# A change to a kernel

A Trainium2 kernel in raw Bass. Each change is traced through the code before it is run; then its result is given, and at the end why.

## The inputs

The reference program's inputs, by name, type and shape:

~~~text
x: float32 [2, 96, 96, 96]
L0_conv_in_proj_w: float32 [384, 96]
L0_conv_off1_w: float32 [192, 192, 3, 3]
L0_conv_off1_b: float32 [192]
L0_conv_bn_gamma: float32 [192]
L0_conv_bn_beta: float32 [192]
L0_conv_bn_mean: float32 [192]
L0_conv_bn_var: float32 [192]
L0_conv_off2_w: float32 [2, 192, 1, 1]
L0_conv_x_proj_weight: float32 [4, 38, 192]
L0_conv_dt_projs_weight: float32 [4, 192, 6]
L0_conv_dt_projs_bias: float32 [4, 192]
L0_conv_A_logs: float32 [768, 16]
L0_conv_Ds: float32 [768]
L0_conv_ln_gamma: float32 [192]
L0_conv_ln_beta: float32 [192]
L0_conv_out_proj_w: float32 [96, 192]
L1_conv_norm_g: float32 [96]
L1_conv_norm_b: float32 [96]
L1_conv_gate_w1: float32 [24, 96]
L1_conv_gate_b1: float32 [24]
L1_conv_gate_w2: float32 [4, 24]
L1_conv_gate_b2: float32 [4]
L1_conv_in_proj_w: float32 [384, 96]
L1_conv_conv_w: float32 [192, 1, 4]
L1_conv_conv_b: float32 [192]
L1_conv_x_proj_w: float32 [38, 192]
L1_conv_dt_proj_w: float32 [192, 6]
L1_conv_dt_proj_b: float32 [192]
L1_conv_A_log: float32 [192, 16]
L1_conv_D: float32 [192]
L1_conv_out_proj_w: float32 [96, 192]
L2_conv_in_proj_w: float32 [384, 96]
L2_conv_conv_w: float32 [192, 1, 3, 3]
L2_conv_conv_b: float32 [192]
L2_conv_x_proj_w: float32 [4, 38, 192]
L2_conv_dt_w: float32 [4, 192, 6]
L2_conv_dt_b: float32 [4, 192]
L2_conv_A_logs: float32 [768, 16]
L2_conv_Ds: float32 [768]
L2_conv_gn_gamma: float32 [192]
L2_conv_gn_beta: float32 [192]
L2_conv_out_proj_w: float32 [96, 192]
L3_conv_in_proj_w: float32 [96, 384]
L3_conv_conv_w: float32 [192, 1, 3, 3]
L3_conv_conv_b: float32 [192]
L3_conv_x_proj_weight: float32 [4, 192, 38]
L3_conv_dt_proj_weight: float32 [4, 192, 6]
L3_conv_dt_proj_bias: float32 [4, 192]
L3_conv_A_log: float32 [192, 16]
L3_conv_D_skip: float32 [192]
L3_conv_ln_gamma: float32 [192]
L3_conv_ln_beta: float32 [192]
L3_conv_out_proj_w: float32 [192, 96]
~~~

## The kernel

This version passes the check below. Parts that the changes do not touch are left out, as marked.

~~~python
from contextlib import ExitStack
import numpy as np
import concourse.bass as bass
from concourse import mybir
F32 = mybir.dt.float32
BF16 = mybir.dt.bfloat16
U16 = mybir.dt.uint16
ALU = mybir.AluOpType
ACT = mybir.ActivationFunctionType
P = 128
IMAGES = 2
CH = 96
HID = 192
TILES = 3
STATES = 16
# ... lines 16 to 19 left out
L = SIDE * SIDE
# ... lines 21 to 26 left out
BC_ROWS = 2 * IMAGES * STATES
DBL_ROWS = BC_ROWS + IMAGES * RANK
PARTS = 3
ONE = 1
RESET_DELTA = 1.0e30
class Phase:
# ... lines 33 to 41 left out
    def sb(self, name, shape, dt=F32):
        return self.stack.enter_context(self.nc.sbuf_tensor(f"{self.name}_{name}", shape, dt))
    def ps(self, name, shape, dt=F32):
        return self.stack.enter_context(self.nc.psum_tensor(f"{self.name}_{name}", shape, dt))
    def sem(self, name):
        self.sems.append(self.stack.enter_context(self.nc.semaphore(f"{self.name}_{name}")))
        self.fresh.append(self.sems[-1])
        return self.sems[-1]
# ... lines 50 to 64 left out
SUB = CHUNK // 3
# ... lines 66 to 98 left out
        x, scale, bias, loaded, stats = group_norm_head(nc, ph, x_d, w)
# ... lines 100 to 107 left out
        eye = ph.sb("eye", [P, P])
# ... lines 109 to 231 left out
    scale = ph.sb("scale", [CH, IMAGES])
# ... lines 233 to 235 left out
    loaded = ph.sem("x_loaded")
# ... lines 237 to 286 left out
def project(nc, l, x_d, w, xs_d, z_d, normed):
    with Phase(nc, f"proj{l}") as ph:
# ... lines 289 to 311 left out
        with ph.block() as block:
# ... lines 313 to 332 left out
            def _(a):
                if normed:
                    a.wait_ge(loaded, 32 + ONE)
                with a.Fori(0, STEPS // 2) as i:
                    for j in range(2):
                        a.wait_ge(z_psum, i * 2 + j + ONE)
                        for b in range(IMAGES):
# ... lines 340 to 342 left out
                            else:
                                last = nc.scalar.activation(xn[:, j, b, :], src, ACT.Identity, bias=bias[:, b:b + 1],
                                                            scale=scale[:, b:b + 1])
# ... lines 346 to 371 left out
def conv_depthwise(nc, l, w, xs_d, u_d):
    with Phase(nc, f"conv{l}") as ph:
# ... lines 374 to 381 left out
        loaded = ph.sem("loaded")
# ... lines 383 to 386 left out
        with ph.block() as block:
# ... lines 388 to 404 left out
            def _(t):
                t.wait_ge(loaded, 16 * (2 + TILES) + ONE)
                t.wait_ge(edges, 2 + ONE)
                with t.Fori(0, STEPS // 2) as i:
                    for j in range(2):
                        t.wait_ge(u_stored[j], i * 16 + ONE)
                        for m in range(TILES):
                            for tap in range(TAPS):
                                dy, dx = divmod(tap, 3)
                                last = nc.tensor.matmul(psum[j][:, m, 0:N], taps[:, tap, m // 2, :],
                                                        grid[:, m, bass.ds(i * (2 * ROWS) + (j * ROWS + dy), ROWS), dx:dx + SIDE],
                                                        start=(tap == 0), stop=(tap == TAPS - 1))
                        last.then_inc(conv_done, 1)
            @block.scalar
            def _(a):
                a.wait_ge(loaded, 16 * (2 + TILES) + ONE)
                with a.Fori(0, STEPS // 2) as i:
                    for j in range(2):
                        a.wait_ge(conv_done, i * 2 + (j + 1) + ONE)
                        for m in range(TILES):
                            last = nc.scalar.activation(u_o[:, j, m, :], psum[j][:, m, 0:N], ACT.Silu, bias=bias[:, m:m + 1])
                        last.then_inc(u_ready, 1)
def conv_sampled(nc, w, xs_d, u_d):
    with Phase(nc, "conv0") as ph:
# ... lines 429 to 434 left out
        scale = ph.sb("scale", [P, TILES])
# ... lines 436 to 449 left out
        loaded = ph.sem("loaded")
# ... lines 451 to 457 left out
        spread = ph.sem("spread")
# ... lines 459 to 463 left out
        with ph.block() as block:
            @block.sync
            def _(sp):
# ... lines 467 to 470 left out
                with sp.Fori(0, STEPS // 2) as i:
# ... lines 472 to 477 left out
            def _(g):
                g.memset(grid[:, :, 0, :], 0.0).then_inc(edges, 1)
                g.memset(grid[:, :, PADDED - 1, :], 0.0).then_inc(edges, 1)
                with g.Fori(0, STEPS // 2) as i:
                    for j in range(2):
                        g.wait_ge(tanh_done, i * 2 + (j + 1) + ONE)
                        g.wait_ge(spread, i * 6 + 3 * j + ONE)
                        g.sem_inc(passed, 1)
                        g.tensor_scalar(frac[:, 1, :], frac[:, 0, :], 0.5, 0.5, ALU.mult, ALU.add).then_inc(frac_ready, 1)
            @block.tensor
            def _(t):
                t.wait_ge(loaded, 16 * 7 + ONE)
                t.wait_ge(edges, 2 + ONE)
                with t.Fori(0, STEPS // 2) as i:
                    for j in range(2):
                        t.wait_ge(gelu_done, i * 6 + 3 * j + ONE)
                        for m in range(TILES):
                            n = 0
                            for tap in range(TAPS):
                                dy, dx = divmod(tap, 3)
                                for src, blk in FEEDS[m]:
                                    last = nc.tensor.matmul(p_conv[:, m, 0:N], taps[:, tap, blk, :],
# ... lines 500 to 502 left out
                        last.then_inc(conv_done, 1)
                        t.wait_ge(gelu_done, i * 6 + (3 * j + 3) + ONE)
                        for m in range(TILES):
                            last = nc.tensor.matmul(p_off[:, 0:N], off_w[:, m, :], gel[:, m, :], start=(m == 0), stop=(m == 2))
                        last.then_inc(off_done, 1)
                        t.wait_ge(frac_ready, i * 2 + (j + 1) + ONE)
                        for m in range(TILES):
                            v = 3 * j + m
                            t.wait_ge(lerp, i * (6 * STEP) + max(v - 1, 0) * STEP + ONE)
                            for axis in range(2):
                                last = nc.tensor.matmul(p_frac[v % 2][:, axis, 0:N], off_sel[:, axis, m, :], frac[:, 1, :],
                                                        start=True, stop=True)
                            last.then_inc(spread, 1)
            @block.scalar
            def _(a):
# ... lines 518 to 521 left out
                with a.Fori(0, STEPS // 2) as i:
                    for j in range(2):
                        a.wait_ge(conv_done, i * 2 + (j + 1) + ONE)
                        a.wait_ge(off_done, i * 2 + j + ONE)
                        for m in range(TILES):
                            nc.scalar.activation(gel[:, m, :], p_conv[:, m, 0:N], ACT.Gelu, bias=shift[:, m:m + 1],
                                                 scale=scale[:, m:m + 1]).then_inc(gelu_done, 1)
# ... lines 529 to 532 left out
            def _(d):
                nc.vector.memset(eps[:], 1e-5).then_inc(consts, 1)
                d.wait_ge(consts, 2 + ONE)
                nc.vector.reciprocal(scale[:], tmp[:]).then_inc(consts, 1)
                d.wait_ge(consts, 3 + ONE)
                nc.vector.tensor_tensor(scale[:], scale[:], bn[:, 1, :], ALU.mult).then_inc(consts, 1)
                nc.vector.tensor_tensor(shift[:], bn[:, 0, :], bn[:, 3, :], ALU.subtract).then_inc(consts, 1)
                d.wait_ge(consts, 5 + ONE)
                nc.vector.tensor_tensor(tmp[:], shift[:], scale[:], ALU.mult).then_inc(consts, 1)
                d.wait_ge(consts, 6 + ONE)
                nc.vector.tensor_tensor(shift[:], tmp[:], bn[:, 2, :], ALU.add).then_inc(consts, 1)
                d.wait_ge(loaded, 16 * 7 + ONE)
                d.wait_ge(edges, 2 + ONE)
                with d.Fori(0, STEPS // 2) as i:
                    for j in range(2):
                        for m in range(TILES):
# ... lines 549 to 558 left out
                            d.wait_ge(spread, i * 6 + (v + 1) + ONE)
                            d.wait_ge(lerp, s + 1 + ONE)
                            nc.vector.tensor_tensor(top[:], diff[:, 0:ROWS, :], fx, ALU.mult).then_inc(lerp, 1)
                            nc.vector.tensor_tensor(bot[:], diff[:, 1:ROWS + 1, :], fx, ALU.mult).then_inc(lerp, 1)
                            d.wait_ge(lerp, s + 2 + ONE)
                            nc.vector.tensor_tensor(top[:], top[:], here, ALU.add).then_inc(lerp, 1)
                            d.wait_ge(lerp, s + 3 + ONE)
                            nc.vector.tensor_tensor(bot[:], bot[:], below, ALU.add).then_inc(lerp, 1)
# ... lines 567 to 569 left out
                            nc.vector.tensor_tensor(bot[:], bot[:], fy, ALU.mult).then_inc(lerp, 1)
                            d.wait_ge(lerp, s + 7 + ONE)
                            d.wait_ge(u_stored[j], i * 16 + ONE)
                            nc.vector.tensor_tensor(u_o[:, j, m, :].rearrange("p (r c) -> p r c", c=SIDE), bot[:], top[:],
                                                    ALU.add).then_inc(lerp, 1)
def prepare(nc, l, w, map_d, map_cols, delta_d, du_d, bc_d, useq_d):
    with Phase(nc, f"prep{l}") as ph:
        causal = l == 1
        DW = CHUNK
# ... lines 579 to 596 left out
        delta = ph.sb("delta", [P, 2, DW])
        du = ph.sb("du", [P, 2, DW])
# ... lines 599 to 602 left out
        loaded = ph.sem("loaded")
# ... lines 604 to 631 left out
        with ph.block() as block:
            @block.sync
            def _(sp):
# ... lines 635 to 642 left out
                with sp.Fori(0, DIRS * CHUNKS // 2) as i:
                    for j in range(2):
# ... lines 645 to 648 left out
                        for part, (buf, ready) in enumerate(((hi, hi_ready), (mid, mid_ready), (lo, lo_ready))):
                            sp.wait_ge(ready, i * 2 + (j + 1) + ONE)
                            sp.sem_inc(sp_passed, 1)
                            rows = IMAGES * STATES
# ... lines 653 to 655 left out
                        for m in range(TILES):
# ... lines 657 to 659 left out
                            sp.dma_start(du_d[:, m, bass.ds(at, DW)], du[:, v % 2, :]).then_inc(du_stored[v % 2], 16)
                            if l == 0:
                                sp.wait_ge(reset_done, i * 6 + (v + 1) + ONE)
                            sp.dma_start(delta_d[:, m, bass.ds(at, DW)], delta[:, v % 2, :]).then_inc(delta_stored[v % 2], 16)
# ... lines 664 to 670 left out
            def _(g):
                g.wait_ge(loaded, 16 * n_loads + ONE)
                for k in range(DIRS):
# ... lines 674 to 676 left out
                    with g.Fori(0, CHUNKS // 2) as i:
# ... lines 678 to 698 left out
            def _(t):
                t.wait_ge(loaded, 16 * n_loads + ONE)
                for k in range(DIRS):
                    with t.Fori(0, CHUNKS // 2) as i:
                        for j in range(2):
                            it = i * 2 + (k * CHUNKS + j)
                            if causal:
                                t.wait_ge(raw_ready, it * TILES + TILES + ONE)
                                t.wait_ge(halo_ready, it * 2 + (k + 2) + ONE)
                                for m in range(TILES):
                                    for n in range(3):
                                        q = m * 3 + n
                                        t.wait_ge(useq_ready, it * 9 + max(q - 1, 0) + ONE)
                                        for tap in range(SEQ_TAPS):
                                            last = nc.tensor.matmul(p_conv[:, (q + j) % 2, 0:SUB], taps[:, tap, m // 2, :],
                                                                    raw[:, m, n * SUB + tap:n * SUB + tap + SUB],
                                                                    start=(tap == 0), stop=(tap == SEQ_TAPS - 1))
                                        last.then_inc(conv_done, 1)
# ... lines 717 to 721 left out
                            for n in range(3):
                                for m in range(TILES):
                                    last = nc.tensor.matmul(p_dbl[:, n, 0:SUB], wx[:, k, m, :], useq[:, j, m, n * SUB:(n + 1) * SUB],
                                                            start=(m == 0), stop=(m == 2))
                            last.then_inc(dbl_done, 1)
                            t.wait_ge(dtv_ready, it + 1 + ONE)
                            for m in range(TILES):
                                t.wait_ge(delta_ready, it * 3 + m + ONE)
                                for n in range(3):
                                    last = nc.tensor.matmul(p_dt[:, n, 0:SUB], wdt[BC_ROWS:DBL_ROWS, k, m, :],
                                                            dtv[BC_ROWS:DBL_ROWS, n * SUB:(n + 1) * SUB], start=True, stop=True)
                                last.then_inc(dt_done, 1)
            @block.scalar
            def _(a):
                a.wait_ge(loaded, 16 * n_loads + ONE)
                for k in range(DIRS):
                    with a.Fori(0, CHUNKS // 2) as i:
                        for j in range(2):
# ... lines 740 to 750 left out
                            nc.scalar.activation(dtv[BC_ROWS:DBL_ROWS, :].rearrange("p (n s) -> p n s", n=3),
                                                 p_dbl[BC_ROWS:DBL_ROWS, :, 0:SUB], ACT.Copy).then_inc(dtv_ready, 1)
                            a.wait_ge(bc_stored, it * 96 + ONE)
                            a.wait_ge(lo_ready, it + ONE)
                            nc.scalar.activation(hi[:].rearrange("p (n s) -> p n s", n=3), p_dbl[0:BC_ROWS, :, 0:SUB],
                                                 ACT.Copy).then_inc(hi_ready, 1)
                            a.wait_ge(rest_ready, it + 1 + ONE)
                            nc.scalar.activation(mid[:], rest[:], ACT.Copy).then_inc(mid_ready, 1)
                            for m in range(TILES):
                                v = 3 * j + m
                                a.wait_ge(capped, it * 3 + (m + 1) + ONE)
                                nc.scalar.activation(sp_b[:, v % 2, :], sp_b[:, v % 2, :], ACT.Exp).then_inc(exp_done, 1)
# ... lines 763 to 765 left out
            def _(d):
                d.sem_inc(du_ready, DU_FREE)
                d.wait_ge(loaded, 16 * n_loads + ONE)
                for k in range(DIRS):
                    with d.Fori(0, CHUNKS // 2) as i:
                        for j in range(2):
# ... lines 772 to 777 left out
                            nc.vector.tensor_tensor(lo[:], rest[:], mid[:], ALU.subtract).then_inc(lo_ready, 1)
                            for m in range(TILES):
                                v = 3 * j + m
                                x3 = p_dt[:, :, 0:SUB]
                                b = dtb[:, k, m:m + 1]
                                d.wait_ge(dt_done, it * 3 + (m + 1) + ONE)
                                d.wait_ge(delta_ready, it * 3 + m + ONE)
                                nc.vector.tensor_scalar(sp_b[:, v % 2, :].rearrange("p (n s) -> p n s", n=3), x3, b, 40.0,
                                                        ALU.add, ALU.min).then_inc(capped, 1)
                                d.wait_ge(log_done, it * 3 + (m + 1) + ONE)
                                uses = i * 48 + (k * (CHUNKS // 2) * 48 + 16 * (v // 2))
                                d.wait_ge(delta_stored[v % 2], uses + ONE)
                                d.wait_ge(du_stored[v % 2], uses + ONE)
                                nc.vector.scalar_tensor_tensor(out=delta[:, v % 2, :].rearrange("p (n s) -> p n s", n=3), in0=x3,
                                                               scalar=b, in1=sp_b[:, v % 2, :].rearrange("p (n s) -> p n s", n=3),
                                                               op0=ALU.add, op1=ALU.max).then_inc(delta_ready, 1)
                                d.wait_ge(delta_ready, it * 3 + (m + 1) + ONE)
                                nc.vector.tensor_tensor(du[:, v % 2, :], delta[:, v % 2, :], useq[:, j, m, :],
                                                        ALU.mult).then_inc(du_ready, 1)
                                if l == 0:
                                    d.wait_ge(du_ready, it * 3 + (DU_FREE + m + 1) + ONE)
                                    nc.vector.memset(delta[:, v % 2, :].rearrange("p (w n) -> p w n", n=WINDOW)[:, :, 0:1],
                                                     RESET_DELTA).then_inc(reset_done, 1)
STEP_T = 1024
SCAN_CHUNKS = L // STEP_T
UNROLL = 3
# ... lines 804 to 813 stand in the diff
        H = T // 2
        a_all = ph.sb("a_all", [P, DIRS, UNITS])
        a_cur = ph.sb("a_cur", [P, UNITS])
        sel = ph.sb("sel", [PARTS * IMAGES * STATES, UNITS, P], BF16)
        eye = ph.sb("eye", [P, P])
        delta = ph.sb("delta", [P, UNROLL, TILES, T])
        du = ph.sb("du", [P, UNROLL, TILES, T])
        bc = ph.sb("bc", [PARTS * IMAGES * STATES, UNROLL, 2, T], BF16)
        da = ph.sb("da", [P, DA_SLOTS, T])
# ... lines 823 to 828 stand in the diff
        p_y = ph.ps("p_y", [P, T])
        consts = ph.sem("consts")
        a_ready = ph.sem("a_ready")
        loaded = [ph.sem(f"loaded{s}") for s in range(UNROLL)]
# ... lines 833 to 841 stand in the diff
        y_ready = ph.sem("y_ready")
        y_stored = ph.sem("y_stored")
# ... lines 844 to 857 stand in the diff
                sp.dma_start(a_all[:], w["alog"]).then_inc(consts, 16)
                sp.dma_start(sel[:].bitcast(U16), w["sel"]).then_inc(consts, 16)
                sp.dma_start(eye[:], w["eye"]).then_inc(consts, 16)
                def load(at, s):
                    sp.dma_start(delta[:, s], delta_d[:, :, bass.ds(at, T)]).then_inc(loaded[s], 16)
                    sp.dma_start(du[:, s], du_d[:, :, bass.ds(at, T)]).then_inc(loaded[s], 16)
                    sp.dma_start(bc[:, s], bc_d[:, :, bass.ds(at, T)].rearrange("t r n -> r t n")).then_inc(loaded[s], 16)
                def store(g, at):
                    sp.wait_ge(y_ready, g * TILES + TILES + ONE)
                    sp.dma_start(y_d[:, :, bass.ds(at, T)], y[:]).then_inc(y_stored, 16)
                for s in range(UNROLL):
                    load(s * T, s)
# ... lines 870 to 876 stand in the diff
                sp.wait_ge(y_stored, 16 * ALL + ONE)
            @block.gpsimd
            def _(g):
                with g.Fori(0, DIRS) as k:
                    g.wait_ge(scanned, k * (SCAN_CHUNKS * UNITS) + ONE)
                    g.wait_ge(state_ready, k * ((SCAN_CHUNKS + 1) * UNITS) + ONE)
                    g.sem_inc(passed, 1)
# ... lines 884 to 894 stand in the diff
                nc.scalar.activation(a_all[:], a_all[:], ACT.Exp).then_inc(a_ready, 1)
                with a.Fori(0, DIRS) as k:
                    a.wait_ge(a_ready, k + 1 + ONE)
                    a.wait_ge(da_ready, k * (SCAN_CHUNKS * UNITS) + ONE)
                    nc.scalar.activation(a_cur[:], a_all[:, bass.ds(k, 1), :].rearrange("p k u -> p (k u)"), ACT.Copy,
# ... lines 900 to 991 stand in the diff
        DW = CHUNK
        acc = ph.sb("acc", [P, 2, L])
        dskip = ph.sb("dskip", [P, TILES, DIRS])
        dsum = ph.sb("dsum", [P, TILES])
        y = ph.sb("y", [P, 2, DW])
        if gated:
            us = ph.sb("us", [P, 2, DW])
            gate = ph.sb("gate", [IMAGES * DIRS, L])
            gsel = ph.sb("gsel", [IMAGES * DIRS, DIRS, TILES, P])
            p_gate = [ph.ps(f"p_gate{j}", [P, 3, 512]) for j in range(2)]
        BN = 512
        NBN = L // BN
        if stat_d is not None:
            bn = ph.sb("bn", [P, NBN, 6])
            mv = ph.sb("mv", [P, TILES, 2])
        consts = ph.sem("consts")
        u_loaded = [ph.sem(f"u_loaded{m}") for m in range(TILES)]
        y_loaded = [ph.sem(f"y_loaded{j}") for j in range(2)]
        skip = ph.sem("skip")
        gated_y = ph.sem("gated_y")
        spread = ph.sem("spread")
        added = ph.sem("added")
        stats = ph.sem("stats")
        stored = [ph.sem(f"stored{m}") for m in range(TILES)]
        stat_stored = ph.sem("stat_stored")
# ... lines 1017 to 1020 left out
        with ph.block() as block:
            @block.sync
            def _(sp):
# ... lines 1024 to 1027 left out
                for m in range(TILES):
# ... lines 1029 to 1032 left out
                    with sp.Fori(0, PER // 2) as i:
# ... lines 1034 to 1048 left out
            if gated:
                @block.tensor
                def _(t):
                    t.wait_ge(consts, 48 + ONE)
                    for m in range(TILES):
                        for k in range(DIRS):
                            with t.Fori(0, CHUNKS // 2) as i:
                                for j in range(2):
# ... lines 1057 to 1059 left out
                                    for n in range(3):
# ... lines 1061 to 1071 left out
                                        last = nc.tensor.matmul(p_gate[j][:, n, 0:SUB], gsel[:, k, m, :], blk, start=True, stop=True)
                                    last.then_inc(spread, 1)
            @block.vector
            def _(d):
                d.sem_inc(added, 2 * PAIRS)
                d.wait_ge(consts, (48 if gated else 16) + ONE)
                nc.vector.tensor_reduce(dsum[:], dskip[:], mybir.AxisListType.X, ALU.add).then_inc(skip, 1)
                d.wait_ge(skip, 1 + ONE)
                for m in range(TILES):
# ... lines 1081 to 1085 left out
                    else:
                        d.wait_ge(u_loaded[m], 16 + ONE)
                        nc.vector.tensor_scalar(acc[:, m % 2, :], acc[:, m % 2, :], dsum[:, m:m + 1], None, ALU.mult).then_inc(skip, 1)
                    d.wait_ge(skip, m + 2 + ONE)
                    for k in range(DIRS):
                        with d.Fori(0, CHUNKS // 2) as i:
                            for j in range(2):
                                it = i * 2 + ((m * DIRS + k) * CHUNKS + j)
                                d.wait_ge(y_loaded[j], i * Y_LOADS + ((m * DIRS + k) * (CHUNKS // 2) + 1) * Y_LOADS + ONE)
                                if gated:
                                    nc.vector.scalar_tensor_tensor(out=y[:, j, :], in0=us[:, j, :], scalar=dskip[:, m, k:k + 1],
                                                                   in1=y[:, j, :], op0=ALU.mult, op1=ALU.add).then_inc(gated_y, 1)
                                    d.wait_ge(gated_y, it * 2 + 1 + ONE)
                                    d.wait_ge(spread, it + 1 + ONE)
# ... lines 1100 to 1103 left out
                                    nc.vector.tensor_tensor(y3, y3, g3, ALU.mult).then_inc(gated_y, 1)
                                    d.wait_ge(gated_y, it * 2 + 2 + ONE)
                                d.wait_ge(added, it * PAIRS + 2 * PAIRS + ONE)
                                for dst, src in walk_pairs(walks[k], i * 2 + j, grid, y[:, j, :]):
                                    nc.vector.tensor_tensor(dst, dst, src, ALU.add).then_inc(added, 1)
# ... lines 1109 to 1117 left out
def finish(nc, l, w, x_d, ym_d, z_d, stat_d, out_d):
    with Phase(nc, f"fin{l}") as ph:
# ... lines 1120 to 1143 left out
        loaded = [ph.sem(f"loaded{j}") for j in range(2)]
# ... lines 1145 to 1158 left out
        LOADS = 48
        with ph.block() as block:
            @block.sync
            def _(sp):
# ... lines 1163 to 1175 left out
                with sp.Fori(0, STEPS // 2 - 1) as i:
# ... lines 1177 to 1184 left out
            def _(t):
                t.wait_ge(consts, 16 * N_CONST + ONE)
                if stat_d is not None:
                    t.wait_ge(head, 3 + ONE)
                    for m in range(TILES):
                        for n, (src, blk) in enumerate(FEED_AVG[m]):
                            last = nc.tensor.matmul(p_a[:, m, 0:2], avg[:, blk, :], mv[:, src, :], start=(n == 0),
                                                    stop=(n == len(FEED_AVG[m]) - 1))
                    last.then_inc(head, 1)
                with t.Fori(0, STEPS // 2) as i:
                    for j in range(2):
                        it = i * 2 + j
                        if layer_norm:
                            t.wait_ge(loaded[j], i * LOADS + LOADS + ONE)
                            t.wait_ge(centred, it + ONE)
                            for m in range(TILES):
                                for n, (src, blk) in enumerate(FEED_AVG[m]):
                                    last = nc.tensor.matmul(p_a[:, m, 0:N], avg[:, blk, :], ym[:, j, src, :], start=(n == 0),
                                                            stop=(n == len(FEED_AVG[m]) - 1))
                            last.then_inc(mean_done, 1)
                            t.wait_ge(squared, it + 1 + ONE)
                            t.wait_ge(dev_done, it + ONE)
                            for m in range(TILES):
                                for n, (src, blk) in enumerate(FEED_AVG[m]):
                                    last = nc.tensor.matmul(p_b[:, m, 0:N], avg[:, blk, :], sq[:, src, :], start=(n == 0),
                                                            stop=(n == len(FEED_AVG[m]) - 1))
                            last.then_inc(var_done, 1)
                        t.wait_ge(gated, it + 1 + ONE)
                        t.wait_ge(out_ready, it + ONE)
                        for b in range(IMAGES):
                            nc.tensor.matmul(p_o[:, b, 0:N], wo[:, 0, :], t_[:, b, :], start=True, stop=False)
                            last = nc.tensor.matmul(p_o[:, b, 0:N], wo[:, 1 + b, :], t_[:, 2, :], start=False, stop=True)
                        last.then_inc(projected, 1)
            @block.scalar
            def _(a):
# ... lines 1220 to 1225 left out
                with a.Fori(0, STEPS // 2) as i:
                    for j in range(2):
                        it = i * 2 + j
                        if layer_norm:
# ... lines 1230 to 1236 left out
                            for m in range(TILES):
                                last = nc.scalar.activation(yc[:, m, :], yc[:, m, :], ACT.Identity, bias=gb[:, 1, m:m + 1],
                                                            scale=gb[:, 0, m:m + 1])
                                last.then_inc(affine, 1)
                        elif stat_d is not None:
                            a.wait_ge(loaded[j], i * LOADS + LOADS + ONE)
                            a.wait_ge(gated, it + ONE)
                            for m in range(TILES):
                                nc.scalar.activation(yc[:, m, :], ym[:, j, m, :], ACT.Identity, bias=sft[:, m:m + 1],
                                                     scale=scl[:, m:m + 1]).then_inc(affine, 1)
            @block.vector
            def _(d):
                nc.vector.memset(eps[:], 1e-6 if l == 2 else 1e-5).then_inc(head, 1)
                if stat_d is not None:
                    d.wait_ge(consts, 16 * N_CONST + ONE)
                    nc.vector.tensor_tensor(s1[:], mv[:, :, 0], mv[:, :, 0], ALU.mult).then_inc(head, 1)
                    d.wait_ge(head, 2 + ONE)
                    nc.vector.tensor_tensor(mv[:, :, 1], mv[:, :, 1], s1[:], ALU.add).then_inc(head, 1)
# ... lines 1255 to 1257 left out
                    nc.vector.tensor_tensor(s1[:], gmv[:, :, 0], gmv[:, :, 0], ALU.mult).then_inc(head, 1)
# ... lines 1259 to 1263 left out
                    nc.vector.tensor_tensor(scl[:], scl[:], gb[:, 0, :], ALU.mult).then_inc(head, 1)
                    d.wait_ge(head, 10 + ONE)
                    nc.vector.tensor_tensor(s1[:], scl[:], gmv[:, :, 0], ALU.mult).then_inc(head, 1)
                    d.wait_ge(head, 11 + ONE)
                    nc.vector.tensor_tensor(sft[:], gb[:, 1, :], s1[:], ALU.subtract).then_inc(head, 1)
                with d.Fori(0, STEPS // 2) as i:
                    for j in range(2):
                        it = i * 2 + j
                        d.wait_ge(loaded[j], i * LOADS + LOADS + ONE)
                        src = yc
                        if layer_norm:
# ... lines 1275 to 1280 left out
                            nc.vector.tensor_tensor(yc[:], yc[:], sq[:], ALU.mult).then_inc(normed, 1)
                            d.wait_ge(affine, i * 6 + (3 * j + 3) + ONE)
                            y_in = yc[:]
                        elif stat_d is not None:
# ... lines 1285 to 1289 left out
                        nc.vector.tensor_tensor(t_[:], y_in, z[:, j], ALU.mult).then_inc(gated, 1)
                        d.wait_ge(projected, it + 1 + ONE)
                        d.wait_ge(stored[j], i * 16 + ONE)
                        nc.vector.tensor_tensor(o[:, j], x[:, j], p_o[:, :, 0:N], ALU.add).then_inc(out_ready, 1)
def program(nc, w, x_in, x_out, layers):
    def dram(name, shape, dt=F32):
        return nc.dram_tensor(name, shape, dt, kind="Internal").ap()
# ... lines 1297 to 1301 left out
    bc_d = dram("bc_d", [2, PARTS * IMAGES * STATES, DIRS * L], BF16)
# ... lines 1303 to 1310 left out
    for n, l in enumerate(layers):
# ... lines 1312 to 1320 left out
        elif l != 1:
# ... lines 1322 to 1333 left out
    both = np.concatenate([v[HI], v[HI]], 0)
# ... lines 1335 to 1354 left out
def in_proj_layout(m):
    out = np.zeros((CH, 2, 3, P), np.float32)
    for half in range(2):
        part = m[:, half * HID:(half + 1) * HID]
        out[:, half, 0] = part[:, LO]
        out[:, half, 1, :HH] = part[:, HI]
        out[:, half, 2, HH:] = part[:, HI]
    return out
def x_proj_layout(m):
    out = np.zeros((P, DIRS, TILES, DBL_ROWS), np.float32)
    for k in range(DIRS):
        dt, b, c = m[k, :RANK].T, m[k, RANK:RANK + STATES].T, m[k, RANK + STATES:].T
        for img in range(IMAGES):
            rows = slice(0, P), slice(img * HH, (img + 1) * HH)
            for part, width, base in ((b, STATES, 0), (c, STATES, 2 * STATES), (dt, RANK, 4 * STATES)):
# ... lines 1370 to 1373 left out
def dt_layout(m):
    out = np.zeros((IMAGES * RANK, DIRS, TILES, P), np.float32)
    for k in range(DIRS):
        for img in range(IMAGES):
            rows = slice(img * RANK, (img + 1) * RANK)
            out[rows, k, img, :] = m[k, LO].T
# ... lines 1380 to 1387 left out
def constants():
# ... lines 1389 to 1393 left out
    sel = np.zeros((PARTS, IMAGES, STATES, TILES, STATES, P), np.float32)
# ... lines 1395 to 1491 left out
~~~

## The check

Each version is built for the chip and then run in the instruction-level simulator with its race detector on. The run must end, and the outputs must be finite and agree with the reference within bounds. A version can fail by a data race, a semaphore race, a deadlock, NaN or inf, wrong values, a read of memory that it has not written, or a refusal by the build. The simulator fills memory that was never written with NaN and refuses most reads of bytes that still belong to an earlier tile. The race detector takes semaphore waits and drains, with what follows from them, as order. Queue order serves between TensorE's matmuls and transposes, except in the row-tile case below; on another engine it does not order a compute instruction's write after an earlier compute instruction's read, whatever the distance. It also counts as data races, when nothing orders them, two engines on one PSUM bank and 32-partition quadrant, reads included; two matmuls from different row tiles of one tiling mode into one bank and quadrant; and two Pool instructions in which different Q7 cores both read or both write the same 16 partitions, the cores being counted from each operand's start partition. A wait on an engine's compute instruction covers its earlier compute instructions. Most reads of SBUF or PSUM bytes last written under another tensor's name are refused, padding included.

## Change 1, to the kernel above

~~~diff
--- before.py
+++ after.py
@@ -804,10 +804,17 @@
 UNITS = TILES * STATES
 DA_SLOTS = 3
 DBU_SLOTS = 3
-H_SLOTS = 4
-HC_SLOTS = 4
+H_SLOTS = 6
+HC_SLOTS = 6
+C_SLOTS = 2
 BANK_SLOTS = 3
-REDUCE_LAG = 4
+REDUCE_LAG = 5
+EVAC_AT = 5
+ROUND = UNROLL * UNITS
+def on_pool(u):
+    return u % 3 != 2
+def pool_units(u):
+    return (u // 3) * 2 + min(u % 3, 2)
 def scan(nc, l, w, delta_d, du_d, bc_d, y_d):
     with Phase(nc, f"scan{l}") as ph:
         T = STEP_T
@@ -823,6 +830,7 @@
         dbu = ph.sb("dbu", [P, DBU_SLOTS, T])
         h = ph.sb("h", [P, H_SLOTS, T])
         hc = ph.sb("hc", [P, HC_SLOTS, T])
+        c_sb = ph.sb("c_sb", [P, C_SLOTS, T])
         y = ph.sb("y", [P, TILES, T])
         state = ph.sb("state", [P, UNITS])
         spread = [ph.ps(f"spread{s}", [P, T]) for s in range(BANK_SLOTS)]
@@ -833,9 +841,11 @@
         da_ready = ph.sem("da_ready")
         b_spread = ph.sem("b_spread")
         c_spread = ph.sem("c_spread")
+        c_copied = ph.sem("c_copied")
         dbu_ready = ph.sem("dbu_ready")
         scanned = ph.sem("scanned")
-        hc_ready = ph.sem("hc_ready")
+        hc_vector = ph.sem("hc_vector")
+        hc_pool = ph.sem("hc_pool")
         state_ready = ph.sem("state_ready")
         passed = ph.sem("passed")
         reduced = ph.sem("reduced")
@@ -844,14 +854,25 @@
         LOADS = 3 * 16
         ROUNDS = SCAN_CHUNKS // UNROLL
         ALL = DIRS * SCAN_CHUNKS
+        R_POOL = pool_units(ROUND)
+        R_VEC = ROUND - R_POOL
         order = []
-        for s in range(UNITS + 2):
-            if s < UNITS:
+        for s in range(ROUND + 2):
+            if s < ROUND:
                 order.append(("b", s))
-            if s >= 2:
+            if 1 <= s <= ROUND and on_pool(s - 1):
+                order.append(("c", s - 1))
+            if s >= 2 and not on_pool(s - 2):
                 order.append(("c", s - 2))
-        slot_of = {item: n % BANK_SLOTS for n, item in enumerate(order)}
+        place = {item: n for n, item in enumerate(order)}
         assert len(order) % BANK_SLOTS == 0
+        def bank(kind, u):
+            return spread[place[(kind, u)] % BANK_SLOTS][:]
+        def wait_product(eng, u, round_pool, round_vec):
+            if on_pool(u):
+                eng.wait_ge(hc_pool, round_pool + (pool_units(u) + 1) + ONE)
+            else:
+                eng.wait_ge(hc_vector, round_vec + (u - pool_units(u) + 1) + ONE)
         with ph.block() as block:
             @block.sync
             def _(sp):
@@ -870,7 +891,6 @@
                 with sp.Fori(0, ALL // UNROLL - 1) as i:
                     for s in range(UNROLL):
                         store(i * UNROLL + s, i * (UNROLL * T) + s * T)
-                        sp.wait_ge(hc_ready, i * (UNROLL * UNITS) + (s + 1) * UNITS + ONE)
                         load(i * (UNROLL * T) + (s + UNROLL) * T, s)
                 for s in range(UNROLL):
                     store(ALL - UNROLL + s, (ALL - UNROLL + s) * T)
@@ -884,11 +904,19 @@
                     g.memset(state[:], 0.0).then_inc(state_ready, UNITS)
                     g.wait_ge(state_ready, k * ((SCAN_CHUNKS + 1) * UNITS) + UNITS + ONE)
                     g.sem_inc(passed, 1)
-                    with g.Fori(0, SCAN_CHUNKS) as c:
-                        for u in range(UNITS):
-                            g.wait_ge(scanned, k * (SCAN_CHUNKS * UNITS) + c * UNITS + (u + 1) + ONE)
+                    with g.Fori(0, ROUNDS) as r:
+                        q = k * (SCAN_CHUNKS * UNITS) + r * ROUND
+                        q_pool = k * (ROUNDS * R_POOL) + r * R_POOL
+                        for u in range(ROUND):
+                            g.wait_ge(scanned, q + (u + 1) + ONE)
                             g.sem_inc(passed, 1)
-                            g.tensor_copy(state[:, u:u + 1], h[:, u % H_SLOTS, T - 1:T]).then_inc(state_ready, 1)
+                            g.tensor_copy(state[:, u % UNITS:u % UNITS + 1], h[:, u % H_SLOTS, T - 1:T]).then_inc(state_ready, 1)
+                            if on_pool(u):
+                                n = pool_units(u)
+                                g.wait_ge(reduced, q + max(u - HC_SLOTS + 1, 0) + ONE)
+                                g.wait_ge(c_copied, q_pool + (n + 1) + ONE)
+                                nc.gpsimd.tensor_tensor(hc[:, u % HC_SLOTS, :], c_sb[:, n % C_SLOTS, :], h[:, u % H_SLOTS, :],
+                                                        ALU.mult).then_inc(hc_pool, 1)
             @block.scalar
             def _(a):
                 a.wait_ge(consts, 48 + ONE)
@@ -900,92 +928,116 @@
                                          scale=-1.0).then_inc(a_ready, 1)
                     a.wait_ge(a_ready, k + 2 + ONE)
                     with a.Fori(0, ROUNDS) as r:
-                        for s in range(UNROLL):
-                            g = k * SCAN_CHUNKS + r * UNROLL + s
-                            q = k * (SCAN_CHUNKS * UNITS) + r * (UNROLL * UNITS) + s * UNITS
-                            def evacuate(m):
-                                a.wait_ge(reduced, q + (m + 1) * STATES + ONE)
-                                if m == 0:
-                                    a.wait_ge(y_stored, g * 16 + ONE)
-                                nc.scalar.activation(y[:, m, :], p_y[:], ACT.Copy).then_inc(y_ready, 1)
-                            a.wait_ge(loaded[s], k * (LOADS * ROUNDS) + r * LOADS + LOADS + ONE)
-                            for u in range(UNITS):
-                                m = u // STATES
+                        q = k * (SCAN_CHUNKS * UNITS) + r * ROUND
+                        q_pool = k * (ROUNDS * R_POOL) + r * R_POOL
+                        chunks = k * SCAN_CHUNKS + r * UNROLL
+                        def evacuate(t):
+                            a.wait_ge(reduced, q + (t + 1) * STATES + ONE)
+                            if t % TILES == 0:
+                                a.wait_ge(y_stored, chunks * 16 + 16 * (t // TILES) + ONE)
+                            nc.scalar.activation(y[:, t % TILES, :], p_y[:], ACT.Copy).then_inc(y_ready, 1)
+                        def copy_c(u):
+                            n = pool_units(u)
+                            a.wait_ge(c_spread, q + (u + 1) + ONE)
+                            a.wait_ge(hc_pool, q_pool + max(n - C_SLOTS + 1, 0) + ONE)
+                            nc.scalar.activation(c_sb[:, n % C_SLOTS, :], bank("c", u), ACT.Copy).then_inc(c_copied, 1)
+                        for u in range(ROUND + 1):
+                            if u < ROUND:
+                                s, v = divmod(u, UNITS)
+                                if v == 0:
+                                    a.wait_ge(loaded[s], k * (LOADS * ROUNDS) + r * LOADS + LOADS + ONE)
                                 a.wait_ge(scanned, q + max(u - DA_SLOTS + 1, 0) + ONE)
-                                nc.scalar.activation(da[:, u % DA_SLOTS, :], delta[:, s, m, :], ACT.Exp,
-                                                     scale=a_cur[:, u:u + 1]).then_inc(da_ready, 1)
-                                if u % STATES == REDUCE_LAG + 1 and u > STATES:
-                                    evacuate(m - 1)
-                            evacuate(TILES - 1)
+                                nc.scalar.activation(da[:, u % DA_SLOTS, :], delta[:, s, v // STATES, :], ACT.Exp,
+                                                     scale=a_cur[:, v:v + 1]).then_inc(da_ready, 1)
+                            if u >= 1 and on_pool(u - 1):
+                                copy_c(u - 1)
+                            if u % STATES == EVAC_AT and u > STATES:
+                                evacuate(u // STATES - 1)
+                        evacuate(UNROLL * TILES - 1)
             @block.tensor
             def _(t):
                 t.wait_ge(consts, 48 + ONE)
                 with t.Fori(0, DIRS) as k:
                     with t.Fori(0, ROUNDS) as r:
-                        for s in range(UNROLL):
-                            g = k * SCAN_CHUNKS + r * UNROLL + s
-                            q = k * (SCAN_CHUNKS * UNITS) + r * (UNROLL * UNITS) + s * UNITS
-                            t.wait_ge(loaded[s], k * (LOADS * ROUNDS) + r * LOADS + LOADS + ONE)
-                            def make(kind, u):
-                                n = order.index((kind, u))
-                                if n < BANK_SLOTS:
-                                    t.wait_ge(hc_ready, q + ONE)
+                        q = k * (SCAN_CHUNKS * UNITS) + r * ROUND
+                        q_pool = k * (ROUNDS * R_POOL) + r * R_POOL
+                        q_vec = k * (ROUNDS * R_VEC) + r * R_VEC
+                        tiles = k * (SCAN_CHUNKS * TILES) + r * (UNROLL * TILES)
+                        def make(kind, u):
+                            n = place[(kind, u)]
+                            if kind == "b" and u % UNITS == 0:
+                                t.wait_ge(loaded[u // UNITS], k * (LOADS * ROUNDS) + r * LOADS + LOADS + ONE)
+                            if n < BANK_SLOTS:
+                                was, v = order[len(order) - BANK_SLOTS + n]
+                                assert was == "c" or v < ROUND
+                                t.wait_ge(c_copied, q_pool + ONE)
+                                t.wait_ge(hc_vector, q_vec + ONE)
+                            else:
+                                was, v = order[n - BANK_SLOTS]
+                                if was == "b":
+                                    t.wait_ge(dbu_ready, q + (v + 1) + ONE)
+                                elif on_pool(v):
+                                    t.wait_ge(c_copied, q_pool + (pool_units(v) + 1) + ONE)
                                 else:
-                                    was, v = order[n - BANK_SLOTS]
-                                    t.wait_ge(dbu_ready if was == "b" else hc_ready, q + (v + 1) + ONE)
-                                for half in range(2):
-                                    last = nc.tensor.matmul(spread[slot_of[(kind, u)]][:, half * H:(half + 1) * H], sel[:, u, :],
-                                                            bc[:, s, 0 if kind == "b" else 1, half * H:(half + 1) * H],
-                                                            start=True, stop=True)
-                                last.then_inc(b_spread if kind == "b" else c_spread, 1)
-                            def reduce(u):
-                                m, n = divmod(u, STATES)
-                                if n == 0:
-                                    t.wait_ge(y_ready, g * TILES + m + ONE)
-                                t.wait_ge(hc_ready, q + (u + 1) + ONE)
-                                for half in range(2):
-                                    last = nc.tensor.matmul(p_y[:, half * H:(half + 1) * H], eye[:],
-                                                            hc[:, u % HC_SLOTS, half * H:(half + 1) * H],
-                                                            start=(n == 0), stop=(n == STATES - 1))
-                                last.then_inc(reduced, 1)
-                            for step in range(UNITS + REDUCE_LAG):
-                                if step < UNITS:
-                                    make("b", step)
-                                if 2 <= step < UNITS + 2:
-                                    make("c", step - 2)
-                                if step >= REDUCE_LAG:
-                                    reduce(step - REDUCE_LAG)
+                                    t.wait_ge(hc_vector, q_vec + (v - pool_units(v) + 1) + ONE)
+                            for half in range(2):
+                                last = nc.tensor.matmul(bank(kind, u)[:, half * H:(half + 1) * H], sel[:, u % UNITS, :],
+                                                        bc[:, u // UNITS, 0 if kind == "b" else 1, half * H:(half + 1) * H],
+                                                        start=True, stop=True)
+                            last.then_inc(b_spread if kind == "b" else c_spread, 1)
+                        def reduce(u):
+                            n = u % STATES
+                            if n == 0:
+                                t.wait_ge(y_ready, tiles + u // STATES + ONE)
+                            wait_product(t, u, q_pool, q_vec)
+                            for half in range(2):
+                                last = nc.tensor.matmul(p_y[:, half * H:(half + 1) * H], eye[:],
+                                                        hc[:, u % HC_SLOTS, half * H:(half + 1) * H],
+                                                        start=(n == 0), stop=(n == STATES - 1))
+                            last.then_inc(reduced, 1)
+                        for step in range(ROUND + REDUCE_LAG):
+                            if step < ROUND:
+                                make("b", step)
+                            if 1 <= step <= ROUND and on_pool(step - 1):
+                                make("c", step - 1)
+                            if 2 <= step < ROUND + 2 and not on_pool(step - 2):
+                                make("c", step - 2)
+                            if step >= REDUCE_LAG:
+                                reduce(step - REDUCE_LAG)
             @block.vector
             def _(d):
                 with d.Fori(0, DIRS) as k:
                     with d.Fori(0, ROUNDS) as r:
-                        for s in range(UNROLL):
-                            q = k * (SCAN_CHUNKS * UNITS) + r * (UNROLL * UNITS) + s * UNITS
-                            kept = k * ((SCAN_CHUNKS + 1) * UNITS) + r * (UNROLL * UNITS) + (s + 1) * UNITS
-                            d.wait_ge(loaded[s], k * (LOADS * ROUNDS) + r * LOADS + LOADS + ONE)
-                            def times_b(u):
-                                d.wait_ge(b_spread, q + (u + 1) + ONE)
-                                nc.vector.tensor_tensor(dbu[:, u % DBU_SLOTS, :], spread[slot_of[("b", u)]][:],
-                                                        du[:, s, u // STATES, :], ALU.mult).then_inc(dbu_ready, 1)
-                            def recur(u):
-                                d.wait_ge(da_ready, q + (u + 1) + ONE)
-                                d.wait_ge(dbu_ready, q + (u + 1) + ONE)
-                                d.wait_ge(state_ready, kept + max(u - H_SLOTS + 1, 0) + ONE)
-                                nc.vector.tensor_tensor_scan(h[:, u % H_SLOTS, :], da[:, u % DA_SLOTS, :], dbu[:, u % DBU_SLOTS, :],
-                                                             state[:, u:u + 1], ALU.mult, ALU.add).then_inc(scanned, 1)
-                            def times_c(u):
-                                d.wait_ge(c_spread, q + (u + 1) + ONE)
-                                d.wait_ge(scanned, q + (u + 1) + ONE)
-                                d.wait_ge(reduced, q + max(u - HC_SLOTS + 1, 0) + ONE)
-                                nc.vector.tensor_tensor(hc[:, u % HC_SLOTS, :], spread[slot_of[("c", u)]][:],
-                                                        h[:, u % H_SLOTS, :], ALU.mult).then_inc(hc_ready, 1)
-                            for step in range(UNITS + 2):
-                                if step < UNITS:
-                                    times_b(step)
-                                if 1 <= step <= UNITS:
-                                    recur(step - 1)
-                                if step >= 2:
-                                    times_c(step - 2)
+                        q = k * (SCAN_CHUNKS * UNITS) + r * ROUND
+                        kept = k * ((SCAN_CHUNKS + 1) * UNITS) + r * ROUND + UNITS
+                        def times_b(u):
+                            s, v = divmod(u, UNITS)
+                            if v == 0:
+                                d.wait_ge(loaded[s], k * (LOADS * ROUNDS) + r * LOADS + LOADS + ONE)
+                            d.wait_ge(b_spread, q + (u + 1) + ONE)
+                            d.wait_ge(scanned, q + max(u - DBU_SLOTS + 1, 0) + ONE)
+                            nc.vector.tensor_tensor(dbu[:, u % DBU_SLOTS, :], bank("b", u), du[:, s, v // STATES, :],
+                                                    ALU.mult).then_inc(dbu_ready, 1)
+                        def recur(u):
+                            d.wait_ge(da_ready, q + (u + 1) + ONE)
+                            d.wait_ge(dbu_ready, q + (u + 1) + ONE)
+                            d.wait_ge(state_ready, kept + max(u - H_SLOTS + 1, 0) + ONE)
+                            d.wait_ge(reduced, q + max(u - H_SLOTS + 1, 0) + ONE)
+                            nc.vector.tensor_tensor_scan(h[:, u % H_SLOTS, :], da[:, u % DA_SLOTS, :], dbu[:, u % DBU_SLOTS, :],
+                                                         state[:, u % UNITS:u % UNITS + 1], ALU.mult, ALU.add).then_inc(scanned, 1)
+                        def times_c(u):
+                            d.wait_ge(c_spread, q + (u + 1) + ONE)
+                            d.wait_ge(scanned, q + (u + 1) + ONE)
+                            d.wait_ge(reduced, q + max(u - HC_SLOTS + 1, 0) + ONE)
+                            nc.vector.tensor_tensor(hc[:, u % HC_SLOTS, :], bank("c", u), h[:, u % H_SLOTS, :],
+                                                    ALU.mult).then_inc(hc_vector, 1)
+                        for step in range(ROUND + 2):
+                            if step < ROUND:
+                                times_b(step)
+                            if 1 <= step <= ROUND:
+                                recur(step - 1)
+                            if step >= 2 and not on_pool(step - 2):
+                                times_c(step - 2)
 def merge(nc, l, w, u_d, useq_d, gate_d, y_d, ym_d, stat_d):
     with Phase(nc, f"merge{l}") as ph:
         gated = l == 1
~~~

### Trace

1. Hunks in order.
- Constants: `H_SLOTS` and `HC_SLOTS` become 6. `C_SLOTS`, `EVAC_AT`, `ROUND = 144`, `on_pool` and `pool_units` are new, and `REDUCE_LAG` is 5.
- Buffers: `c_sb` [P, 2, T] is added.
- Semaphores: `c_copied` is added, and `hc_ready` splits into `hc_vector` and `hc_pool`.
- Bank order: `order` spans a round of 144 units. The Pool units' "c" items come at s-1 and the others at s-2. `bank` and `wait_product` are new.
- Sync: the `hc_ready` wait before a reload goes.
- Pool: it copies the state and multiplies two of every three units.
- Scalar: `copy_c` moves C from PSUM to SBUF, and evacuation is renumbered.
- Tensor: `make` and `reduce` run over a round.
- Vector: `times_c` runs for u % 3 == 2 only, and waits are added to `times_b` and `recur`.

2. Space. One T row is 4 KiB per partition. In KiB: delta 36, du 36, bc 12, da 12, dbu 12, h 24, hc 24, c_sb 8, y 12, sel 12, and about 2 for the rest, so about 190 of the roughly 208 usable. In PSUM, three spreads of two banks and p_y's two make eight. Both fit.

3. New operands. The Pool product reads `c_sb` and `h` and writes `hc`, all SBUF. The Trainium skill says GPSIMD cannot touch PSUM, and `copy_c` on ScalarE exists so that it need not. `times_c` has one PSUM input. All are legal.

4. The order list, by hand. s=0: b0. s=1: b1, c0. s=2: b2, c1. s=3: b3 only, because unit 2 is not a Pool unit and unit 1 is. s=4: b4, c3, c2. s=5: b5, c4. s=6: b6. s=7: b7, c6, c5. Places: b0 0, b1 1, c0 2, b2 3, c1 4, b3 5, b4 6, c3 7, c2 8, b5 9, c4 10, b6 11. The tail is b143, c142, c143. The length is 288, a multiple of 3. The TensorE step loop calls `make` in the same sequence.

5. Bank reuse. c2 (place 8, bank 2) follows b3 and waits `dbu_ready` 4. c3 (place 7, bank 1) follows c1 and waits `c_copied` 2. b6 (place 11) follows c2 and waits `hc_vector` 1. At a round's start, n = 0, 1, 2 follow b143, c142, c143, and the full `c_copied` and `hc_vector` totals are waited for. `times_c(143)` comes after `times_b(143)` on Vector, so its increment covers b143. The overwrites are ordered.

6. Are the reads ordered? Every "c" matmul group does `last.then_inc(b_spread if kind == "b" else c_spread, 1)`, in issue order: c0 gives 1, c1 gives 2, c3 gives 3, c2 gives 4, c4 gives 5, c6 gives 6, c5 gives 7 (the base `ONE` left aside). The consumers wait by unit number: `c_spread, q + (u + 1) + ONE`.
- `copy_c(0)` waits 1, `copy_c(1)` waits 2: exact.
- `copy_c(3)` waits 4, which c2 supplies after c3: late but safe.
- `copy_c(4)` waits 5: exact.
- `times_c(2)` waits 3, and the third increment is c3's. c2's matmul is the fourth. The wait does not cover c2.
- `times_c(5)` waits 6, supplied by c6, while c5 is the seventh. The pattern repeats at u = 8, 11 and so on.
- `times_c(143)` waits 144; c143 is last, so this one is exact.

7. Does another wait order c2 before `times_c(2)`? Vector at step 4 runs `times_b(4)`, `recur(3)`, `times_c(2)`.
- `times_b(4)` waits `b_spread` 5, from b4 at place 6, before c2. Its `scanned` 2 is Vector's own.
- `recur(3)` waits `da_ready` 4. ScalarE issues da(3) at its u=3, before `copy_c(3)`, which runs at u=4 and is the first ScalarE instruction to wait for `c_spread` 4. So da(3) knows nothing of c2.
- `recur(3)` also waits `state_ready` and `reduced` at offset 0, and `dbu_ready` 4 is Vector's own.
- `times_c(2)` itself waits `scanned` 3 and `reduced` 0.
None follows from c2. The read of `spread[2]` for c2 and the matmul writing it are unordered. They also share PSUM banks and all four quadrants. The Trainium skill says such simultaneous TensorE writes and VectorE reads are a `PSUM_COLLISION`.

8. Could the run stop earlier? Unit 0: b0, da(0), `recur(0)`, `copy_c(0)` with `c_spread` 1, Pool with `scanned` 1 and `c_copied` 1. Unit 1 is alike. c3 needs `c_copied` 2, given at ScalarE's u=2, whose da(2) waits nothing. c2 needs dbu(3), which needs only `scanned` 1. `copy_c(3)` needs `hc_pool` 1. `reduce(0)` at step 5 needs `hc_pool` 1, already reachable. No cycle shows. `evacuate(0)` at u=21 waits `reduced` 16; `reduce(15)` comes at step 20, whose b20 and c19 need only earlier units, so it is reachable.

9. Other slots. `h` slot u-6: `recur` waits `state_ready` u-5 for the state copy and `reduced` u-5 for the product, which covers both Pool and Vector readers. `hc` slot u-6: both producers wait `reduced` u-5. `c_sb`: `copy_c` waits `hc_pool` n-1, freeing slot n-2. Pool's `c_copied` n+1 matches ScalarE's increasing n. `dbu`: `scanned` u-2 frees slot u-3. `state` column u % 48: the copy of u-48 precedes `state_ready` u-5.

10. The removed Sync wait. `store` waits `y_ready` for all three tiles of the chunk; that follows `reduced` for its 48 units, hence their products, their "c" matmuls, the scans, `du` and the ScalarE reads of `delta`. A reload after it is ordered.

11. Weighing. Space, operands, slot reuse, reload and progress hold. The fault is the exchange of c3 and c2 in production against the unit-numbered `c_spread` wait in `times_c`. It is present on every schedule as missing order, first at unit 2 of the first round. Old bank contents (b3's spread) could also give wrong values, but the unordered matmul write and Vector read should be reported first. The forecast is a data race on `spread[2]`.

Verdict before the run: it fails with a data race (chance of passing: 3 in 100).

### Result

The version failed with a data race.

~~~text
PsumBankConflict: PSUM bank conflict (core 0): DVE READ(scan0_spread2) and the earlier PE WRITE(scan0_spread2) both use PSUM bank 4, partitions 0-31, and nothing orders them: the earlier instruction is PE instruction #2514 and engine DVE is only synchronized with PE instructions through #2513.
Prior Instruction I-6043 :  PE Matmult wait:S[scan0_dbu_ready]>=R[PE_tmp_6040] out=[dt.float32@scan0_spread2_set:[[1024, 128], [1, 512]]] in=[dt.bfloat16@scan0_bc_set+1024:[[6144, 96], [1, 512]], dt.bfloat16@scan0_sel_set+256:[[6144, 96], [1, 128]]] start_tensor_calc=True stop_tensor_calc=True tile_size=(128, 128) tile_position=(0, 0) 
Current Instruction I-7996 : DVE TensorTensor wait:S[scan0_reduced]>=R[DVE_tmp_7943] out=[dt.float32@scan0_hc_set+2048:[[6144, 128], [1, 1024]]] in=[dt.float32@scan0_spread2_set:[[1024, 128], [1, 1024]], dt.float32@scan0_h_set+2048:[[6144, 128], [1, 1024]]] op=AluOpType.mult  update:S[scan0_hc_vector]++1
~~~

## Trying a fix

Step 6 found it. I-6043, PE #2514, is c2's first matmul (`sel` offset 256); I-7996 is `times_c(2)` (`hc` offset 2048), covered only through #2513, c3's last. The `c_spread` waits must count by production order; `copy_c` needs the same numbering, though it is merely late.

~~~diff
--- before.py
+++ after.py
@@ -866,4 +866,5 @@
                 order.append(("c", s - 2))
         place = {item: n for n, item in enumerate(order)}
+        c_turn = {u: n + 1 for n, u in enumerate([v for kind, v in order if kind == "c"])}
         assert len(order) % BANK_SLOTS == 0
         def bank(kind, u):
@@ -939,5 +940,5 @@
                         def copy_c(u):
                             n = pool_units(u)
-                            a.wait_ge(c_spread, q + (u + 1) + ONE)
+                            a.wait_ge(c_spread, q + c_turn[u] + ONE)
                             a.wait_ge(hc_pool, q_pool + max(n - C_SLOTS + 1, 0) + ONE)
                             nc.scalar.activation(c_sb[:, n % C_SLOTS, :], bank("c", u), ACT.Copy).then_inc(c_copied, 1)
@@ -1027,5 +1028,5 @@
                                                          state[:, u % UNITS:u % UNITS + 1], ALU.mult, ALU.add).then_inc(scanned, 1)
                         def times_c(u):
-                            d.wait_ge(c_spread, q + (u + 1) + ONE)
+                            d.wait_ge(c_spread, q + c_turn[u] + ONE)
                             d.wait_ge(scanned, q + (u + 1) + ONE)
                             d.wait_ge(reduced, q + max(u - HC_SLOTS + 1, 0) + ONE)
~~~

`c_turn` gives 4 for unit 2, 3 for unit 3, 7 for unit 5 and 144 for unit 143, so each consumer waits for its own matmuls. The later Vector wait could close a cycle, but c2 needs only `times_b(3)` and c3 only `c_copied` 2, both earlier. Round totals stay 144 and no memory is added. What remains is a fault elsewhere that the first one hid; slots, reloads and evacuation recount cleanly, so a pass is expected. Chance of passing: 91 in 100.

The patched version passed the check.

The run confirms that waits numbered by production order remove the race, and that no further fault shows in the simulator; the patched version was not run on a chip. This is a cure: it gives up no overlap and no part of the change. Of the two changed waits, only the one in `times_c` is needed for order; it takes its number from `c_turn`, which the first hunk defines. "Merely late" fits `copy_c` where u % 3 is 0 and u is at least 3; where u % 3 is 1 it was exact. No run tested the hunks apart.

## Why change 1 failed

The deciding rule comes from the code: where, the base `ONE` left aside, one engine's compute instructions make all the increments of a semaphore, as TensorE's matmuls do for `c_spread`, a wait for a count covers the first increments of that semaphore in the order in which they are made, whatever unit the awaited number was meant to name. In the kernel before the change every "c" item came at `s - 2`, so issue order equalled unit order.

The bank rule is in the check and on the Trainium skill's PSUM page, where a TensorE write and a VectorE read together raise `PSUM_COLLISION` and the read mostly returns wrong data. A chip is therefore exposed, to b3's old contents too; not run.

The trace in hindsight. Steps 6 and 7 decided it and hold: the first gives the exchanged increments, the second closes the other routes.

Step 8 has a false word: dbu(3) "needs only `scanned` 1". `times_b(3)` also waits `b_spread` 4, supplied by b3 at place 5; progress is unaffected.

The patched version leaves the slot counts, the removed Sync wait and the space unchanged, so the doubts closed in steps 2, 9 and 10 hold in the simulator. It also ends, which supports step 8's finding of no cycle. Step 2's "about 2 for the rest" takes `DIRS` from left-out lines.

To carry over. When a change reorders which units a producer serves while consumers wait on one shared counter by unit number, write out the producer's issue order and check which increment reaches each awaited count.
